# A change to a kernel

A Trainium2 kernel in raw Bass. Each change is traced through the code before it is run; then its result is given, and at the end why.

## The inputs

From the reference program:

~~~python
kernel_name = 'mk_seq_postln_d1_jaxref_r8_00a292'
~~~

The reference program's inputs, by name, type and shape:

~~~text
L0_attn_x: float32 [8, 512, 128]
L0_attn_W_in: float32 [128, 288]
L0_attn_w_conv: float32 [4, 1, 288]
L0_attn_b_conv: float32 [288]
L0_attn_theta: float32 [1, 1, 32, 4, 4]
L0_attn_decay_slopes: float32 [28]
L0_attn_anchor_slopes: float32 [4]
L0_attn_score_scale: float32 [32]
L0_attn_deriv_logits: float32 [3]
L0_attn_norm_scale: float32 [32]
L0_attn_W_re: float32 [16, 4]
L0_attn_W_im: float32 [16, 4]
L0_attn_W_out: float32 [128, 128]
L0_ffn_Wqkv: float32 [6, 128, 3072]
L0_ffn_q_scale: float32 [6, 64]
L0_ffn_k_scale: float32 [6, 64]
L0_ffn_Wo: float32 [6, 1024, 128]
L0_ffn_ln_g: float32 [6, 128]
L0_ffn_ln_b: float32 [6, 128]
L0_ffn_W1: float32 [6, 128, 682]
L0_ffn_b1: float32 [6, 682]
L0_ffn_W2: float32 [6, 341, 128]
L0_ffn_b2: float32 [6, 128]
~~~

## The kernel

This version passes the check below. Parts that the changes do not touch are left out, as marked.

~~~python
from contextlib import ExitStack
import numpy as np
import concourse.bass as bass
from concourse import mybir
F32 = mybir.dt.float32
BF16 = mybir.dt.bfloat16
F32R = mybir.dt.float32r
I32 = mybir.dt.int32
ALU = mybir.AluOpType
ACT = mybir.ActivationFunctionType
AX = mybir.AxisListType
P = 128
B, L, D = 8, 512, 128
TILES = L // P
# ... lines 15 to 21 left out
DEPTH, HEADS, DH, WIN = 6, 16, 64, 32
DEPTH_RUN = DEPTH
INNER = HEADS * DH
PAIRS = HEADS // 2
HID = int(D * 4 * 2 / 3)
CHUNKS = [(c, min(P, HID - c)) for c in range(0, HID, P)]
PAD = WIN + 1
# ... lines 29 to 31 left out
def constants():
    f = np.float32
    ident = np.eye(P, dtype=f)
# ... lines 35 to 41 left out
    half = np.arange(0, DH, 2, dtype=f)
# ... lines 43 to 63 left out
        self.sem, self.names, self.at = sem, names, 0
# ... lines 65 to 76 left out
    def __init__(self, sem, per=1):
        self.sem, self.per = sem, per
# ... lines 79 to 95 left out
def state_space_layer(nc, a, XT, X1T, ident):
    ORDER = [c + 4 * i for c in range(4) for i in range(2)]
    with ExitStack() as ctx:
        def sb(name, shape, dt=F32):
            return ctx.enter_context(nc.sbuf_tensor("a_" + name, shape, dt))
        def sem(name):
            return ctx.enter_context(nc.semaphore("a_" + name))
        bank = [ctx.enter_context(nc.psum_tensor(f"a_bank{i}", [P, 512], F32)) for i in range(8)]
# ... lines 104 to 107 left out
        top, weights, total = sb("top", [P, 1]), sb("weights", [P, 3]), sb("total", [P, 1])
# ... lines 109 to 158 left out
        PROJ, VALUES, SPREAD, OUT = {2: 0, 0: 1, 1: 0}, 1, 2, 3
        CUM, MAPPED, SQUARES = [4, 5], 6, 7
# ... lines 161 to 341 left out
        def _(act):
# ... lines 343 to 346 left out
            act.activation(soft[:, 1:2], soft[:, 0:1], ACT.Exp, scale=-1.0).then_inc(scalar_ready, 1)
# ... lines 348 to 350 left out
            act.activation(time_w[:, :], time_w[:, :], ACT.Exp, scale=-1.0).then_inc(scalar_ready, 1)
# ... lines 352 to 413 left out
        def _(pe):
# ... lines 415 to 420 left out
            def body(r, feat, sums, norm):
# ... lines 422 to 425 left out
                def cumulate(k):
# ... lines 427 to 429 left out
                    def products():
                        for t in range(TILES):
                            cols, rows = slice(P * t, P * t + P), slice(P * c, P * c + P)
                            mm = pe.matmul(bank[CUM[k % 2]][:, cols], moments[:, t, rows], late[:, 0:P], start=True, stop=(t == 0))
                            if t:
                                earlier = tiles_before[:, t - 2, rows] if t >= 2 else moments[:, 0, rows]
                                mm = pe.matmul(bank[CUM[k % 2]][:, cols], earlier, late[:, P:2 * P], start=False, stop=True)
# ... lines 437 to 446 left out
                def turn_tiles(name, to, source):
                    def products():
                        for t in range(TILES):
                            mm = pe.transpose(bank[to][:, P * t:P * t + P], source(t), ident[:, :])
                        return mm
                    do(name, products)
                def out_products():
                    for t in range(TILES):
                        mm = pe.matmul(bank[OUT][:, P * t:P * t + P], yg[:, P * t:P * t + P], w_out[:, :], start=True, stop=True)
# ... lines 456 to 503 left out
        def _(pool):
            pool.sem_inc(pool_s.sem, ONE)
            def body(r, feat, sums, norm):
# ... lines 507 to 512 left out
                def phases(t):
# ... lines 514 to 518 left out
                    do(f"feat_phase{t}", lambda: pool.tensor_tensor(
                        phase[:, t % 2, :].rearrange("p (c m) -> p c m", m=M), theta[:, :, :],
                        values[:, t, :].unsqueeze(2).to_broadcast([P, P, M]), ALU.mult))
# ... lines 522 to 529 left out
                for i in range(2):
                    after(dve_s, f"feat_im{i + 1}")
                    first = tiles_before[:, 0, :] if i else moments[:, 0, :]
                    do(f"feat_before{i}", lambda: pool.tensor_tensor(tiles_before[:, i, :], first, moments[:, i + 1, :], ALU.add), True)
            rounds(pool, body)
def attention_layers(nc, a, XT, ident):
    with ExitStack() as ctx:
        def sb(name, shape, dt=F32):
            return ctx.enter_context(nc.sbuf_tensor("b_" + name, shape, dt))
        def event(name, per=1):
            return Event(ctx.enter_context(nc.semaphore("b_" + name)), per)
        proj = [ctx.enter_context(nc.psum_tensor(f"b_proj{i}", [P, 512], F32)) for i in range(2)]
        scores = ctx.enter_context(nc.psum_tensor("b_scores", [P, 2, 512], F32))
        turned = [ctx.enter_context(nc.psum_tensor(f"b_turned{i}", [P, 4, P], F32)) for i in range(2)]
        mix = ctx.enter_context(nc.psum_tensor("b_mix", [P, 2, 512], F32))
        wqk = sb("wqk", [P, 2 * INNER])
        w_hi, w_lo = sb("w_hi", [P, 2 * INNER], F32R), sb("w_lo", [P, 2 * INNER], F32R)
        wvT, wo = sb("wvT", [DH, HEADS, D]), sb("wo", [DH, HEADS, D])
        wvo = sb("wvo", [P, HEADS, D])
        w1_wide = 2 * HID + P - CHUNKS[-1][1]
        w1_hi, w1_lo = sb("w1_hi", [P, w1_wide], F32R), sb("w1_lo", [P, w1_wide], F32R)
        w2 = sb("w2", [P, len(CHUNKS), D])
        vectors, vec = sb("vectors", [P, DEPTH, 9]), sb("vec", [P, 9])
        B1, B1_GATE, LN_G, LN_B, B2 = 0, 3, 6, 7, 8
        rope, qk_scale = sb("rope", [P, TILES, 2, 2, DH]), sb("qk_scale", [P, 2, 2, DH])
        table = sb("table", [P, TILES, 2, 2, DH])
# ... lines 556 to 578 stand in the diff
        fixed_made, tables_made, vec_made = event("fixed_made", 3), event("tables_made"), event("vec_made")
        b2_made = event("b2_made")
        weights_split = event("weights_split", 8)
# ... lines 582 to 588 stand in the diff
        squares_summed = event("squares_summed", 4)
        norm_step = event("norm_step", 4)
        logged, rooted = event("logged"), event("rooted")
        rope_summed, normed = event("rope_summed", 4), event("normed", 4)
        qk_turned, qk_placed = event("qk_turned", 4), event("qk_placed", 4)
        carried = event("carried")
        scored = event("scored", 2)
# ... lines 596 to 602 stand in the diff
        f_staged, f_turned, f_copied = event("f_staged"), event("f_turned"), event("f_copied")
        f_norm_step, f_normed = event("f_norm_step", 4), event("f_normed")
        f_back, f_scaled = event("f_back"), event("f_scaled", 2)
        f_low = event("f_low")
        w1_split = event("w1_split", 2)
        f_gate, f_value = event("f_gate", 3), event("f_value", 3)
        gated, hidden = event("gated", 3), event("hidden", 3)
# ... lines 610 to 615 stand in the diff
        def lags(t, prev, new):
            return new, (new or t < 1) and (prev or t >= 1), (new or t < 2) and (prev or t >= 2)
        def norm_columns(prev, t, cur, n, it):
            return slice(0 if cur else 32, 32 + TILES if prev and t == 3 else 32), n if cur else it * TILES
# ... lines 620 to 645 left out
        def _(sp):
# ... lines 647 to 650 left out
            with sp.Fori(0, DEPTH_RUN) as layer:
# ... lines 652 to 657 left out
                wait(sp, wvo_made, layer - 1)
                sp.dma_start(wvT[:, :, :], one(a["WvT"]).rearrange("o p h n -> p (o h) n")).then_inc(wvo_loaded.sem, 16)
                sp.dma_start(wo[:, :, :], one(a["Wo"]).rearrange("o (h p) n -> p (o h) n", p=DH)).then_inc(wvo_loaded.sem, 16)
                wait(sp, weights_split, layer)
                sp.dma_start(wqk[:, 0:2 * HID], one(a["W1"]).rearrange("o p n -> p (o n)")).then_inc(w1_loaded.sem, 16)
                wait(sp, f_out, layer * B - 1)
                sp.dma_start(w2[:, 0:2, :], a["W2"][bass.ds(layer, 1), 0:2 * P].rearrange("o (c p) n -> p (o c) n", p=P)).then_inc(w2_loaded.sem, 16)
# ... lines 665 to 671 stand in the diff
                dve.sem_inc(ev.sem, 2 * ev.per)
            for x in (w1_hi, w1_lo):
                dve.memset(x[:, 2 * HID:].bitcast(F32), 0.0)
# ... lines 675 to 678 left out
            dve.tensor_copy(ident16[:, :], ident[:, :])
            dve.tensor_copy(mask[:, :, :], mask32[:, :, :]).then_inc(fixed_made.sem, 1)
            def make_vec(layer):
                rd = layer * B - 1
                for ev in (hidden, f_scaled, gated):
                    wait(dve, ev, rd)
# ... lines 685 to 690 left out
            def body(layer, it, s, before, older, first, new, ahead, following, second=False):
                prev = before is not None
                if first:
                    dve.wait_ge(qkv_loaded.sem, layer * 16 + 16)
                    wait(dve, qk_projected, it * TILES - 1)
                    for j in range(4):
                        cols = slice(512 * j, 512 * j + 512)
# ... lines 698 to 701 left out
                    wait(dve, rotated, it * TILES - 1)
                    for q in range(2):
                        for c in range(2):
                            tb = dve.tensor_tensor(table[:, :, q, c, :], rope[:, :, q, c, :],
                                                   qk_scale[:, q, c, :].unsqueeze(1).to_broadcast([P, TILES, DH]), ALU.mult)
                    tb.then_inc(tables_made.sem, 1)
                    wait(dve, tables_made, layer)
                    if not prev:
                        make_vec(layer)
                        make_b2(layer)
                for t in range(TILES):
# ... lines 713 to 718 stand in the diff
                            at = PAD + P * ((t - 3) % TILES)
                            x = at_slot(slice(0, P), s if t >= 3 else before)[:, at:at + P]
                            dve.tensor_tensor(x, x, mix[:, 0, 0:P], ALU.add).then_inc(attn_added.sem, 1)
                    if cur:
# ... lines 723 to 729 stand in the diff
                            dve.tensor_tensor(qk[:, i, j, :].rearrange("p (h c d) -> p h c d", c=2, d=DH // 2), heads, cos, ALU.mult)
                            wait(dve, rope_summed, n - 1, j)
# ... lines 732 to 740 stand in the diff
                        for k in range(TILES):
                            st = dve.bn_stats(stats[:, k, :], xn[:, k, :])
                        st.then_inc(f_norm_step.sem, 1)
# ... lines 744 to 749 left out
                        dve.tensor_scalar(ss[:, 32:], mv[:, :, 1], LN_EPS, None, ALU.add).then_inc(f_norm_step.sem, 1)
                        wait(dve, f_norm_step, it - 1, 2)
                    if cur or prev and t == 3:
                        x, y, h = ss[:, cols], inv[:, i, cols], half[:, cols]
                        dve.scalar_tensor_tensor(out=x, in0=x, scalar=1e-24, in1=x, op0=ALU.max, op1=ALU.max).then_inc(norm_step.sem, 1)
                    add_attention()
                    if older is not None and t == 0:
                        wait(dve, f_out, it - 2)
                        z = at_slot(slice(0, P), older)[:, PAD:]
                        dve.scalar_tensor_tensor(out=z, in0=mix[:, 1, :], scalar=b2[:, 0:1], in1=z,
                                                 op0=ALU.add, op1=ALU.add).then_inc(f_added.sem, 1)
                        if second:
                            wait(dve, f_added, it - 2)
                            make_b2(layer)
# ... lines 764 to 773 stand in the diff
                        wait(dve, norm_step, round, 1)
                        dve.tensor_tensor(h, h, x, ALU.mult).then_inc(norm_step.sem, 1)
                        wait(dve, norm_step, round, 2)
                        dve.scalar_tensor_tensor(out=y, in0=h, scalar=1.5, in1=y, op0=ALU.add, op1=ALU.mult).then_inc(norm_step.sem, 1)
                    if prev and t == 3:
# ... lines 779 to 784 stand in the diff
                        wait(dve, f_value, it - 1, c)
                        dve.scalar_tensor_tensor(out=hid[0:rows, c, :], in0=value_in[c][0:rows], scalar=vec[0:rows, B1 + c:B1 + c + 1],
                                                 in1=hid[0:rows, c, :], op0=ALU.add, op1=ALU.mult).then_inc(hidden.sem, 1)
                    if l1:
                        for j in range(2):
                            wait(dve, top_found, n - 1, j)
                            wait(dve, p_turned, n - 2)
                            dve.tensor_tensor(half_heads(prob, j), s3[j], wide(top, j), ALU.subtract).then_inc(subtracted.sem, 1)
                    if l1:
                        for j in range(2):
                            wait(dve, exped, n - 1, j)
                            if j == 0:
                                wait(dve, weighed, n - 2)
                            dve.tensor_reduce(half_heads(total, j), half_heads(prob, j), AX.X, ALU.add).then_inc(totalled.sem, 1)
                        wait(dve, totalled, n - 1)
                        dve.reciprocal(total[:, :], total[:, :]).then_inc(inverted.sem, 1)
                        wait(dve, inverted, n - 1)
                    if prev and t == 3:
                        wait(dve, f_scaled, it - 1)
# ... lines 804 to 810 left out
                        dve.tensor_copy(w1_hi[:, 0:2 * HID], wqk[:, 0:2 * HID]).then_inc(w1_split.sem, 1)
                        wait(dve, w1_split, layer, 0)
                        dve.tensor_tensor(w1_lo[:, 0:2 * HID], wqk[:, 0:2 * HID], w1_hi[:, 0:2 * HID].bitcast(F32), ALU.subtract).then_inc(w1_split.sem, 1)
# ... lines 814 to 820 stand in the diff
            def body(layer, it, s, before, older, first, new, ahead, following, second=False):
                prev = before is not None
                for t in range(TILES):
                    cur, l1, l2 = lags(t, prev, new)
                    n = it * TILES + t
# ... lines 826 to 832 stand in the diff
                            ch = slice(DH * h, DH * h + DH)
                            at = PAD - WIN + P * (t % TILES) - h
                            cp = act.activation(xs[ch, t % 2, :], at_slot(ch, s)[:, at:at + WIN + P], ACT.Identity)
                        cp.then_inc(staged.sem, 1)
                        wait(act, staged, n, 0)
                        act.activation(x_hi[:, t % 2, :], xs[:, t % 2, WIN:], ACT.Identity).then_inc(staged.sem, 1)
                    def square(j, t):
                        n = it * TILES + t
                        wait(act, qk_projected, n, j)
                        wait(act, squares_summed, n - 1, j)
                        act.activation(sq[:, j, :], proj[j % 2][:, :], ACT.Square).then_inc(squared.sem, 1)
                    def place_qk(p):
                        o, j = (t - 1) % 2, TURNS[p]
                        wait(act, qk_turned, n - 1, p)
                        pairs = slice(4 * (j % 2), 4 * (j % 2) + 4)
                        if j < 2:
                            cp = act.activation(qT[:, pairs, :], turned[j % 2][:, :, :], ACT.Identity)
                        else:
                            for h in range(2):
# ... lines 852 to 864 stand in the diff
                        act.activation(hid[0:rows, c, :], gate_in[c][0:rows], ACT.Gelu,
                                       bias=vec[0:rows, B1_GATE + c:B1_GATE + c + 1]).then_inc(gated.sem, 1)
                    if cur and t == 0 and not ahead:
                        stage(0, s)
                        square(0, 0)
                        square(1, 0)
                    if l1:
                        place_qk(0)
                        place_qk(1)
                    if cur and t < TILES - 1:
                        stage(t + 1, s)
                    elif cur and following is not None:
                        stage(TILES, following)
                    if cur:
                        square(2, t)
                        square(3, t)
                    if prev and t == 3:
                        wait(act, f_turned, it - 1)
                        act.activation(xn[:, :, :].rearrange("p t d -> p (t d)"), mix[:, 1, :], ACT.Identity).then_inc(f_copied.sem, 1)
# ... lines 884 to 893 stand in the diff
                        act.activation(log[:, cols], ss[:, cols], ACT.Ln).then_inc(logged.sem, 1)
                        wait(act, logged, round)
                        wait(act, normed, round - 2)
                        act.activation(inv[:, i, cols], log[:, cols], ACT.Exp, scale=-0.5).then_inc(rooted.sem, 1)
                    if l1:
                        o = (t - 1) % 2
                        wait(act, qk_placed, n - 1)
                        act.activation(kT[:, 1 - o, :, :, 0:WIN].rearrange("p c n t -> p (c n) t"),
                                       kT[:, o, :, :, P:].rearrange("p c n t -> p (c n) t"), ACT.Identity).then_inc(carried.sem, 1)
                    if prev and t == 3:
                        wait(act, f_norm_step, it - 1)
# ... lines 905 to 935 stand in the diff
                        for h in range(2):
                            ch = slice(DH * h, DH * h + DH)
                            cp = act.activation(xf[ch, :], at_slot(ch, before)[:, PAD - h:PAD - h + L], ACT.Identity)
                        cp.then_inc(f_staged.sem, 1)
                    if prev and t == 3:
                        open_gate(0)
                        open_gate(1)
                        if cur and following is not None:
                            square(0, t + 1)
                            square(1, t + 1)
                        open_gate(2)
                        act.preload_act_table_set("natural_log_exp_and_others")
                    if first and t == 2:
                        for j in range(4):
                            wait(act, wvo_made, layer, j)
                            act.activation(wvo[:, 4 * j:4 * j + 4, :], turned[j % 2][:, :, :], ACT.Identity).then_inc(wvo_placed.sem, 1)
# ... lines 952 to 958 stand in the diff
                    n, i = it * TILES + t, t % 2
                    wait(pool, staged, n)
                    wait(pool, qk_projected, n - 2)
# ... lines 962 to 973 stand in the diff
                        if j == 1 and (t < TILES - 1 or following is not None):
                            stage_low(t + 1)
                    wait(pool, norm_step, n)
                    for j in TURNS:
                        wait(pool, rope_summed, n, j)
                        x = qk[:, i, j, :].rearrange("p (h d) -> p h d", d=DH)
                        pool.tensor_tensor(x, x, inv[:, i, 8 * j:8 * j + 8].unsqueeze(2).to_broadcast([P, 8, DH]),
                                           ALU.mult).then_inc(normed.sem, 1)
                def weigh(n):
                    wait(pool, inverted, n - 1)
                    for j in range(2):
                        x = prob[:, 8 * j:8 * j + 8, :]
                        pool.tensor_tensor(x, x, total[:, 8 * j:8 * j + 8].unsqueeze(2).to_broadcast([P, 8, 2 * WIN]),
                                           ALU.mult).then_inc(weighed.sem, 1)
                for t in range(TILES):
                    cur, l1, _ = lags(t, prev, new)
                    n = it * TILES + t
                    i = t % 2
                    if cur and t == 0 and not ahead:
                        stage_low(0)
                    if cur:
                        prepare(t, n, i)
                    if l1:
                        weigh(n)
# ... lines 998 to 1004 stand in the diff
            def body(layer, it, s, before, older, first, new, ahead, following, second=False):
                prev = before is not None
                for t in range(TILES):
                    cur, l1, l2 = lags(t, prev, new)
                    n = it * TILES + t
                    l3 = (new or t < 3) and (prev or t >= 3)
                    i = t % 2
                    def project(j, t):
                        n, i = it * TILES + t, t % 2
                        cols = slice(512 * j, 512 * j + 512)
                        if first and t == 0:
# ... lines 1016 to 1027 stand in the diff
                    def turn_qk(p):
                        j = TURNS[p]
# ... lines 1030 to 1039 stand in the diff
                            wait(pe, wvo_placed, layer, 2 + p)
# ... lines 1041 to 1056 stand in the diff
                            wait(pe, carried, n - 2)
                        wait(pe, qk_placed, n - 1, 2 + j)
                        wait(pe, subtracted, n - 2, j)
                        if prev and t == 0:
                            wait(pe, (gated, hidden)[j], it - 2, 2)
                        pe.matmul(scores[:, j, :], ident16[:, :], mask[:, 0 if t == 1 else 1, :],
                                  start=True, stop=False, skip_group_check=True)
                        for c in range(4):
                            for w in range(TILES):
                                q = slice(WIN * w, WIN * w + WIN)
                                mm = pe.matmul(scores[q, j, P * c:P * c + P].rearrange("p (n k) -> p n k", n=2), qT[:, 4 * j + c, q],
                                               kT[:, (t - 1) % 2, 4 * j + c, :, WIN * w:WIN * w + 2 * WIN],
                                               start=False, stop=True, skip_group_check=True)
                        mm.then_inc(scored.sem, 1)
# ... lines 1071 to 1077 stand in the diff
                        if h and c == PAIRS - 1:
                            mm.then_inc(attn_projected.sem, 1)
                    def feed():
                        wait(pe, w1_split, layer - 1 if first else layer)
                        wait(pe, f_scaled, it - 1, 0)
                        wait(pe, subtracted, n - 1 if l1 else it * TILES - 1)
# ... lines 1084 to 1090 stand in the diff
                            for out, at in ((gate_in[c], HID + c0), (value_in[c], c0)):
                                pe.matmul(out, w1_hi[:, at:at + P], xn_hi[:, :], start=True, stop=False)
                                pe.matmul(out, w1_lo[:, at:at + P], xn_hi[:, :], start=False, stop=False)
# ... lines 1094 to 1099 left out
                    if cur and t == 0 and not ahead:
                        project(0, 0)
                        project(1, 0)
                    if l1:
# ... lines 1104 to 1107 left out
                    if older is not None and t == 0:
                        wait(pe, placed, n - 3 if l3 else (it - 1) * TILES - 1)
                        pe.wait_ge(w2_loaded.sem, (layer - 1 if first or second else layer) * 32 + 32)
                        for c, (c0, rows) in enumerate(CHUNKS):
                            wait(pe, hidden, it - 2, c)
                            mm = pe.matmul(mix[:, 1, :], w2[0:rows, c, :], hid[0:rows, c, :], start=(c == 0), stop=(c == 2))
                        mm.then_inc(f_out.sem, 1)
                    if prev and t == 3:
                        wait(pe, f_staged, it - 1)
                        wait(pe, placed, n - 3 if l3 else it * TILES - 1)
                        for k in range(TILES):
                            mm = pe.transpose(mix[:, 1, P * k:P * k + P], xf[:, P * k:P * k + P], ident[:, :])
                        mm.then_inc(f_turned.sem, 1)
                    if cur:
                        project(2, t)
                        project(3, t)
                    if l1:
                        turn_qk(2)
# ... lines 1126 to 1171 stand in the diff
                        pe.wait_ge(wvo_loaded.sem, layer * 32 + 32)
# ... lines 1173 to 1182 stand in the diff
            rounds(pe, body)
def final_norm(nc, a, XT, X1T, ident, out):
    with ExitStack() as ctx:
        def sb(name, shape, dt=F32):
            return ctx.enter_context(nc.sbuf_tensor("c_" + name, shape, dt))
        def sem(name):
            return ctx.enter_context(nc.semaphore("c_" + name))
        bank = [ctx.enter_context(nc.psum_tensor(f"c_bank{i}", [P, TILES, D], F32)) for i in range(2)]
        total, tok = sb("total", [P, 2, L]), sb("tok", [P, 2, TILES, D])
        stats, mv = sb("stats", [P, TILES, 6]), sb("mv", [P, TILES, 2])
        dev, eps, pause = sb("dev", [P, TILES]), sb("eps", [P, 1]), sb("pause", [P, 1])
        added, turned, deviation = sem("added"), sem("turned"), sem("deviation")
# ... lines 1195 to 1200 left out
        def _(dve):
            dve.sem_inc(steps.sem, ONE + len(steps.names))
            dve.memset(eps[:, :], LN_EPS)
            with dve.Fori(0, B // 2) as s2:
# ... lines 1205 to 1208 left out
                for q in range(2):
                    s = s2 * 2 + q
                    dve.wait_ge(turned, s + 3)
# ... lines 1212 to 1223 left out
        def _(pool):
            pool.sem_inc(turned, 2)
            with pool.Fori(0, B // 2) as s2:
                for q in range(2):
                    s = s2 * 2 + q
                    pool.wait_ge(turned, s + 1)
                    pool.tensor_tensor(total[:, q, :], XT[:, bass.ds(s, 1), PAD:].rearrange("p o t -> p (o t)"),
                                       X1T[:, bass.ds(s, 1), :].rearrange("p o t -> p (o t)"), ALU.add).then_inc(added, 1)
# ... lines 1232 to 1238 left out
        def _(pe):
            with pe.Fori(0, B // 2) as s2:
                for q in range(2):
# ... lines 1242 to 1244 left out
                    for t in range(TILES):
                        mm = pe.transpose(bank[q][:, t, :], total[:, q, P * t:P * t + P], ident[:, :])
                    mm.then_inc(turned, 1)
# ... lines 1248 to 1258 left out
def build(nc, a, out, layers=True):
    with ExitStack() as ctx:
        XT = ctx.enter_context(nc.sbuf_tensor("XT", [P, B, SPAN], F32))
        X1T = ctx.enter_context(nc.sbuf_tensor("X1T", [P, B, L], F32))
        ident = ctx.enter_context(nc.sbuf_tensor("ident", [P, P], F32))
# ... lines 1264 to 1299 left out
~~~

## The check

Each version is built for the chip and then run in the instruction-level simulator with its race detector on. The run must end, and the outputs must be finite and agree with the reference within bounds. A version can fail by a data race, a semaphore race, a deadlock, NaN or inf, wrong values, a read of memory that it has not written, or a refusal by the build. The simulator fills memory that was never written with NaN and refuses most reads of bytes that still belong to an earlier tile.

## Change 1, to the kernel above

~~~diff
--- before.py
+++ after.py
@@ -556,23 +556,21 @@
         mask = sb("mask", [P, 2, 512], BF16)
         ident16 = sb("ident16", [P, P], BF16)
         xs = sb("xs", [P, 2, WIN + P])
-        doubled = sb("doubled", [P, 2, TILES, 2, 2 * WIN])
         x_hi, x_lo = sb("x_hi", [P, 2, P], F32R), sb("x_lo", [P, 2, P], F32R)
-        keys = sb("keys", [P, TILES, TILES, D])
+        keys = sb("keys", [P, TILES, 2, D])
         sq = sb("sq", [P, 4, 512])
         qk, other = sb("qk", [P, 2, 4, 512]), sb("other", [P, 4, 512])
         ss, inv, half = sb("ss", [P, 32 + TILES]), sb("inv", [P, 2, 32 + TILES]), sb("half", [P, 32 + TILES])
         log = sb("log", [P, 32 + TILES])
         qT, kT = sb("qT", [P, PAIRS, P]), sb("kT", [P, 2, PAIRS, 2, WIN + P])
         top, total = sb("top", [P, HEADS]), sb("total", [P, HEADS])
-        prob, probT = sb("prob", [P, HEADS, 2 * WIN]), sb("probT", [P, PAIRS, P])
+        prob, probT = sb("prob", [P, HEADS, 2 * WIN]), sb("probT", [P, HEADS, 2, WIN])
         y = sb("y", [P, PAIRS, 2, P])
         xn_hi, xn_lo = sb("xn_hi", [P, L], F32R), sb("xn_lo", [P, L], F32R)
         hid = sb("hid", [P, 3, L])
         mask32 = hid[:, 0:2, :]
         xf, xn, xnT = hid[:, 0, :], hid[:, 1, :].rearrange("p (t d) -> p t d", d=D), hid[:, 2, :]
         stats, mv = sb("stats", [P, TILES, 6]), sb("mv", [P, TILES, 2])
-        pool_pause = sb("pool_pause", [P, 1])
         pause, shift, b2 = sb("pause", [P, 1]), sb("shift", [P, TILES]), sb("b2", [P, 1])
         fixed_loaded, qkv_loaded, scale_loaded = event("fixed_loaded"), event("qkv_loaded"), event("scale_loaded")
         wvo_loaded, w1_loaded, w2_loaded = event("wvo_loaded"), event("w1_loaded"), event("w2_loaded")
@@ -582,7 +580,6 @@
         wvo_made, wvo_placed = event("wvo_made", 4), event("wvo_placed", 4)
         staged = event("staged", 2)
         low_staged = event("low_staged")
-        tokens_doubled = event("tokens_doubled")
         qk_projected = event("qk_projected", 4)
         squared = event("squared", 4)
         rotated = event("rotated", 4)
@@ -596,7 +593,7 @@
         top_found, subtracted = event("top_found", 2), event("subtracted", 2)
         exped = event("exped", 2)
         totalled, inverted, weighed = event("totalled", 2), event("inverted"), event("weighed", 2)
-        p_turned, p_placed = event("p_turned", 2), event("p_placed", 2)
+        p_turned = event("p_turned", 2)
         keys_turned, keys_placed = event("keys_turned"), event("keys_placed")
         mixed, placed = event("mixed", 4), event("placed", 4)
         attn_projected, attn_added = event("attn_projected"), event("attn_added")
@@ -610,6 +607,7 @@
         f_out, f_added = event("f_out"), event("f_added")
         flat = lambda x: x[:, :, :].rearrange("p c t -> p (c t)")
         gate_in = [scores[:, 0, :], flat(turned[0]), scores[:, 0, :]]
+        windows = [flat(turned[0]), flat(turned[1]), mix[:, 0, :], mix[:, 1, :]]
         value_in = [scores[:, 1, :], flat(turned[1]), scores[:, 1, :]]
         def wait(engine, ev, rounds, part=None):
             engine.wait_ge(ev.sem, ev.value(rounds, part))
@@ -665,7 +663,7 @@
                 sp.dma_start(w2[0:CHUNKS[2][1], 2, :], a["W2"][bass.ds(layer, 1), 2 * P:HID].rearrange("o p n -> p (o n)")).then_inc(w2_loaded.sem, 16)
         @blk.vector
         def _(dve):
-            credit = (rotated, squares_summed, norm_step, top_found, subtracted, totalled, inverted,
+            credit = (rotated, squares_summed, norm_step, top_found, subtracted, p_turned, totalled, inverted,
                       attn_added, f_norm_step, hidden, f_added, tables_made, vec_made, b2_made, fixed_made,
                       weights_split, w1_split, f_low)
             for ev in credit:
@@ -713,6 +711,12 @@
                     cur, l1, l2 = lags(t, prev, new)
                     n = it * TILES + t
                     i = t % 2
+                    def turn_probabilities():
+                        wait(dve, mixed, n - 3)
+                        for j in range(2):
+                            wait(dve, weighed, n - 2, j)
+                            dve.transpose(probT[:, 8 * j:8 * j + 8, :, :].rearrange("p h b q -> p (h b q)"),
+                                          prob[:, 8 * j:8 * j + 8, :].rearrange("p h k -> p (h k)")).then_inc(p_turned.sem, 1)
                     def add_attention():
                         if (new or t < 3) and (prev or t >= 3):
                             wait(dve, attn_projected, n - 3)
@@ -723,7 +727,7 @@
                         wait(dve, qk_turned, n - 2)
                         for j in range(4):
                             kind = j // 2
-                            wait(dve, squared, n, j)
+                            wait(dve, qk_projected, n, j)
                             heads = proj[j % 2][:, :].rearrange("p (h c d) -> p h c d", c=2, d=DH // 2)
                             cos = table[:, t, kind, 0, :].rearrange("p (c d) -> p c d", c=2).unsqueeze(1).to_broadcast([P, 8, 2, DH // 2])
                             sin = table[:, t, kind, 1, :].rearrange("p (c d) -> p c d", c=2).unsqueeze(1).to_broadcast([P, 8, 2, DH // 2])
@@ -732,9 +736,14 @@
                             dve.tensor_tensor(other[:, j, :].rearrange("p (h c d) -> p h c d", c=2, d=DH // 2),
                                               heads[:, :, ::-1, :], sin, ALU.mult).then_inc(rotated.sem, 1)
                             for k in (() , (0, 1), (), (2, 3))[j]:
+                                wait(dve, squared, n, k)
                                 dve.tensor_reduce(ss[:, 8 * k:8 * k + 8], sq[:, k, :].rearrange("p (h d) -> p h d", d=DH),
                                                   AX.X, ALU.add).then_inc(squares_summed.sem, 1)
+                            if l2 and j == 1:
+                                turn_probabilities()
                         wait(dve, squares_summed, n)
+                    elif l2:
+                        turn_probabilities()
                     cols, round = norm_columns(prev, t, cur, n, it)
                     if prev and t == 3:
                         wait(dve, f_copied, it - 1)
@@ -764,10 +773,11 @@
                     half_heads = lambda x, j: x[:, 8 * j:8 * j + 8]
                     wide = lambda x, j: half_heads(x, j).unsqueeze(2).to_broadcast([P, 8, 2 * WIN])
                     s3 = [scores[:, j, :].rearrange("p (h k) -> p h k", k=2 * WIN) for j in range(2)]
+                    def find_top(j):
+                        wait(dve, scored, n - 1, j)
+                        dve.tensor_reduce(half_heads(top, j), s3[j], AX.X, ALU.max).then_inc(top_found.sem, 1)
                     if l1:
-                        for j in range(2):
-                            wait(dve, scored, n - 1, j)
-                            dve.tensor_reduce(half_heads(top, j), s3[j], AX.X, ALU.max).then_inc(top_found.sem, 1)
+                        find_top(0)
                     if cur or prev and t == 3:
                         wait(dve, rooted, round)
                         dve.scalar_tensor_tensor(out=h, in0=y, scalar=-0.5, in1=y, op0=ALU.mult, op1=ALU.mult).then_inc(norm_step.sem, 1)
@@ -779,6 +789,8 @@
                         wait(dve, norm_step, round, 3)
                         dve.scalar_tensor_tensor(out=shift[:, :], in0=mv[:, :, 0], scalar=-1.0, in1=inv[:, i, 32:],
                                                  op0=ALU.mult, op1=ALU.mult).then_inc(f_norm_step.sem, 1)
+                    if l1:
+                        find_top(1)
                     def hide(c):
                         rows = CHUNKS[c][1]
                         wait(dve, gated, it - 1, c)
@@ -814,7 +826,7 @@
             rounds(dve, body)
         @blk.scalar
         def _(act):
-            for ev in (staged, logged, rooted, squared, qk_placed, carried, exped, p_placed, keys_placed, placed, wvo_placed, f_staged, f_copied, f_normed, f_scaled, gated):
+            for ev in (staged, logged, rooted, squared, qk_placed, carried, exped, keys_placed, placed, wvo_placed, f_staged, f_copied, f_normed, f_scaled, gated):
                 act.sem_inc(ev.sem, 2 * ev.per)
             act.preload_act_table_set("natural_log_exp_and_others")
             wait(act, fixed_made, 0)
@@ -826,7 +838,7 @@
                     i = t % 2
                     def stage(t, s):
                         n = it * TILES + t
-                        wait(act, tokens_doubled, n - 2)
+                        wait(act, keys_turned, n - 2)
                         wait(act, low_staged, n - 2)
                         wait(act, qk_projected, n - 2)
                         for h in range(2):
@@ -852,13 +864,12 @@
                                 ch = slice(DH * h, DH * h + DH)
                                 cp = act.activation(kT[ch, o, pairs, h, WIN:], turned[j % 2][ch, :, :], ACT.Identity)
                         cp.then_inc(qk_placed.sem, 1)
-                    def place(j):
-                        wait(act, mixed, n - 2, j)
-                        if j == 0:
+                    def place(w):
+                        wait(act, mixed, n - 2, w)
+                        if w == 0:
                             wait(act, attn_projected, n - 3)
-                        w0, h = 2 * (j // 2), j % 2
-                        act.activation(y[:, :, h, WIN * w0:WIN * w0 + 2 * WIN].rearrange("p c (w q) -> p w c q", q=WIN),
-                                       mix[:, h, :].rearrange("p (w c q) -> p w c q", w=2, q=WIN), ACT.Identity).then_inc(placed.sem, 1)
+                        act.activation(y[:, :, :, WIN * w:WIN * w + WIN].rearrange("p c h q -> p (c h) q"),
+                                       windows[w].rearrange("p (c q) -> p c q", q=WIN), ACT.Identity).then_inc(placed.sem, 1)
                     def open_gate(c):
                         rows = CHUNKS[c][1]
                         wait(act, f_gate, it - 1, c)
@@ -884,10 +895,9 @@
                     if l1:
                         place_qk(2)
                         place_qk(3)
-                    if l2:
-                        for j in range(2):
-                            wait(act, p_turned, n - 2, j)
-                            act.activation(probT[:, 4 * j:4 * j + 4, :], turned[j][:, :, :], ACT.Identity).then_inc(p_placed.sem, 1)
+                    if cur:
+                        wait(act, keys_turned, n)
+                        act.activation(keys[:, t, :, :].rearrange("p b d -> p (b d)"), mix[:, 0, P:3 * P], ACT.Identity).then_inc(keys_placed.sem, 1)
                     if cur or prev and t == 3:
                         cols, round = norm_columns(prev, t, cur, n, it)
                         wait(act, norm_step, round, 0)
@@ -905,31 +915,37 @@
                         for k in range(TILES):
                             cp = act.activation(xn[:, k, :], xn[:, k, :], ACT.Identity, scale=inv[:, i, 32 + k:33 + k], bias=shift[:, k:k + 1])
                         cp.then_inc(f_normed.sem, 1)
-                    if l2:
-                        place(0)
-                        place(1)
                     def scale_norm(x):
                         wait(act, f_back, it - 1)
                         act.activation(x, flat(turned[1]), ACT.Identity, scale=vec[:, LN_G:LN_G + 1],
                                        bias=vec[:, LN_B:LN_B + 1]).then_inc(f_scaled.sem, 1)
+                    def exp(j):
+                        wait(act, subtracted, n - 1, j)
+                        act.activation(prob[:, 8 * j:8 * j + 8, :], prob[:, 8 * j:8 * j + 8, :], ACT.Exp).then_inc(exped.sem, 1)
                     if prev and t == 3:
+                        if l2:
+                            place(0)
+                            place(1)
+                        if l1:
+                            exp(0)
                         scale_norm(xn_hi[:, :])
-                    if l1:
-                        for j in range(2):
-                            wait(act, subtracted, n - 1, j)
-                            act.activation(prob[:, 8 * j:8 * j + 8, :], prob[:, 8 * j:8 * j + 8, :], ACT.Exp).then_inc(exped.sem, 1)
-                    if cur and (t < TILES - 1 or following is not None) and not (prev and t == 3):
-                        square(0, t + 1)
-                        square(1, t + 1)
-                    if cur:
-                        wait(act, keys_turned, n)
-                        act.activation(keys[:, t, :, :].rearrange("p w d -> p (w d)"), flat(turned[0]), ACT.Identity).then_inc(keys_placed.sem, 1)
-                    if prev and t == 3:
+                        if l1:
+                            exp(1)
                         scale_norm(xnT)
                         act.preload_act_table_set("gelu_and_others")
-                    if l2:
-                        place(2)
-                        place(3)
+                        if l2:
+                            place(2)
+                            place(3)
+                    else:
+                        if l1:
+                            exp(0)
+                            exp(1)
+                        if l2:
+                            for w in range(TILES):
+                                place(w)
+                        if cur and (t < TILES - 1 or following is not None):
+                            square(0, t + 1)
+                            square(1, t + 1)
                     if prev and t == 2:
                         wait(act, attn_added, it * TILES - 1)
                         wait(act, f_out, it - 2)
@@ -952,7 +968,7 @@
             rounds(act, body)
         @blk.gpsimd
         def _(pool):
-            for ev in (low_staged, tokens_doubled, rope_summed, normed, weighed):
+            for ev in (low_staged, rope_summed, normed, weighed):
                 pool.sem_inc(ev.sem, 2 * ev.per)
             def body(layer, it, s, before, older, first, new, ahead, following, second=False):
                 def stage_low(t):
@@ -962,12 +978,6 @@
                     pool.tensor_tensor(x_lo[:, i, :], xs[:, i, WIN:], x_hi[:, i, :].bitcast(F32), ALU.subtract).then_inc(low_staged.sem, 1)
                 prev = before is not None
                 def prepare(t, n, i):
-                    wait(pool, keys_turned, n - 2)
-                    pool.tensor_tensor(pool_pause[:, :], ident[:, 0:1], ident[:, 0:1], ALU.add)
-                    for w in range(TILES):
-                        tokens = xs[:, i, WIN * w:WIN * w + 2 * WIN].unsqueeze(1).to_broadcast([P, 2, 2 * WIN])
-                        cp = pool.tensor_copy(doubled[:, i, w, :, :], tokens)
-                    cp.then_inc(tokens_doubled.sem, 1)
                     for j in range(4):
                         wait(pool, rotated, n, j)
                         pool.tensor_tensor(qk[:, i, j, :], qk[:, i, j, :], other[:, j, :], ALU.add).then_inc(rope_summed.sem, 1)
@@ -998,7 +1008,7 @@
             rounds(pool, body)
         @blk.tensor
         def _(pe):
-            for ev in (qk_projected, qk_turned, scored, p_turned, keys_turned, mixed, attn_projected, wvo_made,
+            for ev in (qk_projected, qk_turned, scored, keys_turned, mixed, attn_projected, wvo_made,
                        f_turned, f_back, f_gate, f_value, f_out):
                 pe.sem_inc(ev.sem, 2 * ev.per)
             wait(pe, fixed_made, 0)
@@ -1016,12 +1026,11 @@
                             wait(pe, weights_split, layer, 2 * j + 1)
                         if j == 0:
                             wait(pe, low_staged, n)
-                        if j >= 2:
-                            wait(pe, rotated, n, j - 2)
-                        elif j == 1:
-                            wait(pe, rotated, n - 1, 3)
-                        else:
-                            wait(pe, rotated, n - 1, 2)
+                        for ev in (rotated, squared):
+                            if j >= 2:
+                                wait(pe, ev, n, j - 2)
+                            else:
+                                wait(pe, ev, n - 1, j + 2)
                         pe.matmul(proj[j % 2][:, :], x_hi[:, i, :], w_hi[:, cols], start=True, stop=False)
                         pe.matmul(proj[j % 2][:, :], x_hi[:, i, :], w_lo[:, cols], start=False, stop=False)
                         pe.matmul(proj[j % 2][:, :], x_lo[:, i, :], w_hi[:, cols], start=False, stop=True).then_inc(qk_projected.sem, 1)
@@ -1030,10 +1039,8 @@
                         wait(pe, normed, n - 1, p)
                         if p >= 2:
                             wait(pe, qk_placed, n - 1, p - 2)
-                        elif p == 0:
-                            wait(pe, keys_placed, n - 1)
                         elif l3:
-                            wait(pe, p_placed, n - 3)
+                            wait(pe, placed, n - 3, p)
                         if p < 2 and prev and t == 0:
                             wait(pe, (gated, hidden)[p], it - 2, 1)
                         if p < 2 and first and t == 3:
@@ -1041,16 +1048,13 @@
                         for c in range(4):
                             mm = pe.transpose(turned[j % 2][:, c, :], qk[:, (t - 1) % 2, j, P * c:P * c + P], ident[:, :])
                         mm.then_inc(qk_turned.sem, 1)
-                    def mix_windows(w0):
-                        for w in (w0, w0 + 1):
-                            for h in range(2):
-                                half = slice(DH * h, DH * h + DH)
-                                if w0 and w == w0:
-                                    wait(pe, placed, n - 2, h)
-                                mm = pe.matmul(mix[:, h, 256 * (w - w0):256 * (w - w0) + 256].rearrange("p (c q) -> p c q", q=WIN),
-                                               keys[half, (t - 2) % TILES, w, :], probT[half, :, WIN * w:WIN * w + WIN],
-                                               start=True, stop=True)
-                                if w > w0:
+                    def mix_windows():
+                        for b in range(2):
+                            for w in range(TILES):
+                                q = slice(WIN * w, WIN * w + WIN)
+                                mm = pe.matmul(windows[w].rearrange("p (h q) -> p h q", q=WIN), keys[q, (t - 2) % TILES, b, :],
+                                               probT[q, :, b, :], start=(b == 0), stop=(b == 1))
+                                if b:
                                     mm.then_inc(mixed.sem, 1)
                     def score(j):
                         if j == 0:
@@ -1071,7 +1075,7 @@
                     def map_heads(h, pairs=range(PAIRS)):
                         if first and t == 3:
                             wait(pe, wvo_placed, layer)
-                        wait(pe, placed, n - 3, 2 + h)
+                        wait(pe, placed, n - 3)
                         for c in pairs:
                             mm = pe.matmul(mix[:, 0, 0:P], wvo[:, 2 * c + h, :], y[:, c, h, :],
                                            start=(h == 0 and c == 0), stop=(h == 1 and c == PAIRS - 1))
@@ -1084,7 +1088,6 @@
                         for c, (c0, _) in enumerate(CHUNKS):
                             if c == 1:
                                 wait(pe, f_scaled, it - 1)
-                                wait(pe, keys_placed, n if new else it * TILES - 1)
                             if c == 2:
                                 wait(pe, gated, it - 1, 0)
                                 wait(pe, hidden, it - 1, 0)
@@ -1126,46 +1129,33 @@
                         turn_qk(3)
                     if l3:
                         map_heads(1)
-                    if l2:
-                        for j in range(2):
-                            wait(pe, weighed, n - 2, j)
-                            wait(pe, qk_placed, n - 1 if l1 else n - 2, 2 + j)
-                            for c in range(4):
-                                pr = prob[:, 8 * j + 2 * c:8 * j + 2 * c + 2, :].rearrange("p h k -> p (h k)")
-                                mm = pe.transpose(turned[j][:, c, :], pr, ident[:, :])
-                            mm.then_inc(p_turned.sem, 1)
+                    if cur:
+                        wait(pe, staged, n, 0)
+                        for b in range(2):
+                            mm = pe.transpose(mix[:, 0, P + P * b:2 * P + P * b], xs[:, i, WIN * b:WIN * b + P], ident[:, :])
+                        mm.then_inc(keys_turned.sem, 1)
                     if l1:
                         score(0)
                         score(1)
                     if l2:
-                        wait(pe, p_placed, n - 2)
-                        wait(pe, keys_placed, n - 2)
+                        wait(pe, p_turned, n - 2)
+                        wait(pe, keys_placed, n if cur else n - 2)
                         wait(pe, attn_added, n - 3)
                         if prev and t == 3:
                             wait(pe, f_copied, it - 1)
                         if older is not None and t == 0:
                             wait(pe, f_added, it - 2)
-                        mix_windows(0)
+                        mix_windows()
                     if cur and (t < TILES - 1 or following is not None):
                         project(0, t + 1)
                         project(1, t + 1)
-                    if cur:
-                        wait(pe, tokens_doubled, n)
-                        if l2:
-                            wait(pe, p_placed, n - 2, 0)
-                        elif l1:
-                            wait(pe, qk_placed, n - 1, 2)
-                        for w in range(TILES):
-                            mm = pe.transpose(turned[0][:, w, :], doubled[:, i, w, :, :].rearrange("p r k -> p (r k)"), ident[:, :])
-                        mm.then_inc(keys_turned.sem, 1)
                     if prev and t == 3:
                         wait(pe, f_normed, it - 1)
-                        wait(pe, p_placed, n - 2 if l2 else it * TILES - 1)
+                        if l2:
+                            wait(pe, placed, n - 2, 1)
                         for k in range(TILES):
                             mm = pe.transpose(turned[1][:, k, :], xn[:, k, :], ident[:, :])
                         mm.then_inc(f_back.sem, 1)
-                    if l2:
-                        mix_windows(2)
                     if prev and t == 3:
                         feed()
                     if first and t == 2:
@@ -1173,10 +1163,8 @@
                         for j in range(4):
                             if j >= 2:
                                 wait(pe, wvo_placed, layer, j - 2)
-                            elif j == 0:
-                                wait(pe, keys_placed, n)
                             else:
-                                wait(pe, p_placed, n - 2)
+                                wait(pe, placed, n - 2, j)
                             for c in range(4):
                                 mm = pe.matmul(turned[j % 2][:, c, :], wvT[:, 4 * j + c, :], wo[:, 4 * j + c, :], start=True, stop=True)
                             mm.then_inc(wvo_made.sem, 1)
~~~

### Trace

1. Hunks in the diff's order.
 - SBUF: `doubled` and `pool_pause` go, `keys` becomes `[P, TILES, 2, D]`, and `probT` becomes `[P, HEADS, 2, WIN]`.
 - Events: `tokens_doubled` and `p_placed` go.
 - `windows` names four PSUM banks: turned0, turned1, mix0, mix1.
 - DVE: it takes the `p_turned` credit and gains `turn_probabilities`. The rotation waits on `qk_projected`, and the reductions wait on `squared`. `find_top` is split.
 - ACT: `stage` waits on `keys_turned`, `place(w)` works per window, the key copy reads `mix[:, 0, P:3 * P]`, and the exp/place/square order changes.
 - Pool: the doubling is removed.
 - PE: `project` waits on `rotated` and `squared`. `turn_qk` waits on `placed`. There are two key transposes, one `mix_windows`, and changed waits in `map_heads`, `feed`, f_back and wvo.

2. Space. `keys` falls from 8192 to 4096 bytes per partition. `doubled` (2*4*2*64*4 = 4096) goes. `probT` stays at 16*2*32*4 = 4096. The total shrinks.

3. Does the Vector transpose give the right layout? The Trainium skill says this path transposes 32x32 blocks. The input per j is [128, 512], with free blocks (h, b). Block (w, h, b) gives probT[32w+k, h, b, q] = prob[32w+q, h, 32b+k]. Keys: the transpose of `xs[:, i, WIN*b:WIN*b+P]` puts xs column 32b+32w+k on partition 32w+k. Window w reads columns 32w to 32w+63, so b=0 and b=1 cover it. The product over k, summed over b, is the wanted mix. Heads run as 8j+2c+n in the scores. `(h q)` goes to y `(c h)` with strides 2P and P, and wvo is indexed 2c+h, which agrees.

4. Are the mix matmuls legal? K=32 at partitions 0, 32, 64 and 96, M=128, N=16*32=512, which is one bank. Row tile w writes only bank `windows[w]`, so different row tiles never share a bank. b=0 starts and b=1 stops per bank. `mixed` rises in the order w=0..3 at b=1, and `place(w)` waits on part w.

5. Credits. `p_turned` now rises on DVE, has per 2, and is in DVE's credit list and out of PE's. At n=1 the subtract waits round -1, which the two credit rounds meet. At n=2 the first `turn_probabilities` waits mixed round -1 and weighed round 0. Pool's weigh(1) at step 1 gives the latter.

6. Could step n lock? DVE rotates j=0,1, then needs weighed n-2 (Pool step n-1) and mixed n-3 (PE step n-1). PE's project(2) needs rotated and squared n,0, both earlier. ACT copies keys after place_qk(3), and PE issues those turns before the key transposes. mix_windows needs p_turned n-2 and keys_placed n, and neither needs mixed n-2. At t=3 ACT runs f_copied, key copy, Ln/Exp, f_normed, place(0), place(1), exp(0), scale. DVE's find_top(0) needs scored, which PE posts before mix_windows. No cycle appears.

7. Buffer reuse.
 - probT: rewritten after mixed n-3.
 - prob: DVE transposes n-2 before it subtracts n-1, and waits p_turned.
 - keys slot t: last used by mix_windows at step n-2, before PE posts keys_turned n.
 - xs slot: stage(n+1) waits keys_turned n-1, low_staged and qk_projected.
 - y: place(0) waits attn_projected n-3.

8. PSUM turned banks. mix_windows overwrites them after score has waited qk_placed n-1 parts 2 and 3. The next turn_qk(p) waits placed n-3, p. The pairing with bank p matches the `(gated, hidden)[p]` wait. f_back waits placed n-2,1. In a drain (l2 false at t=3) f_normed follows the t=1 placements on ACT's FIFO. feed's turned0 is covered by f_scaled, which ACT posts after place(0). The wvo products wait placed n-2, j. All are closed.

9. Mix banks. f_turned and f_out wait placed n-3. mix_windows waits attn_added n-3, f_copied and f_added. map_heads waits all of placed n-3 and finishes its sum before the key transposes clear any bits. Columns 0:128 and 128:384 are disjoint.

10. Does anything order the key transposes against DVE's `x, x, mix[:, 0, 0:P]`? PE waits only `staged` before them. DVE may be reading bank mix0 at that time, and ACT's key copy may overlap that read too. No line orders these bank accesses, though the bytes are disjoint. The Trainium skill's PSUM page states that two engines on one bank and quadrant at once collide even at disjoint columns.

11. Same question for proj: DVE now waits only `qk_projected`, while ACT's Square reads the same bank. Read with read has no data hazard, yet the same page counts it as a collision. PE's overwrite waits for both readers. These two places are the remaining exposure. They depend on timing, and on whether the check flags bank use beyond overlapping bytes.

12. Table sets and values. Exp runs before the gelu preload. Window 0 of the first tile reads the same xs columns as the removed doubling did, so no new unwritten byte is read.

13. Weighing. Layout, counts, byte-level reuse and progress all close. The riskiest access is the key transpose into mix0 beside DVE's attention read. Its bytes are separated by columns, and the full-bank rewrite is closed by `wait(pe, attn_added, n - 3)`. The bank overlap remains the one way to fail, as B. A pass is forecast by a narrow margin.

Verdict before the run: it passes the check (chance of passing: 57 in 100).

### Result

The version failed with a data race.

~~~text
PsumBankConflict: PSUM bank conflict (core 0): DVE READ(b_proj0) and the earlier Activation READ(b_proj0) both use PSUM bank 0, partitions 0-31, and nothing orders them: the earlier instruction is Activation instruction #312 and engine DVE is only synchronized with Activation instructions through #311.
Prior Instruction I-5337 : ACT Activation wait:S[b_squares_summed]>=5 out=[dt.float32@b_sq_set:[[2048, 128], [1, 512]]] in=[dt.float32@b_proj0_set:[[512, 128], [1, 512]], 0, 1, 0] func=ActivationFunctionType.Square  update:S[b_squared]++1
Current Instruction I-2372 : DVE TensorTensor wait:S[b_qk_projected]>=9 out=[dt.float32@b_qk_set:[[4096, 128], [1, 512]]] in=[dt.float32@b_proj0_set:[[512, 128], [1, 512]], dt.float32@b_table_set:[[1024, 128], [0, 8], [1, 64]]] op=AluOpType.mult 
~~~

## Trying a fix

Step 11 found it: `b_qk_projected`>=9 (eight credits plus one) releases I-2372's read of `b_proj0` beside Square I-5337, both tile 0, j=0. A repair must order DVE behind `squared`. Step 10's mix0 overlap is the same slip; the patch has the key transposes follow `attn_added`.

~~~diff
--- before.py
+++ after.py
@@ -728,5 +728,5 @@
                         for j in range(4):
                             kind = j // 2
-                            wait(dve, qk_projected, n, j)
+                            wait(dve, squared, n, j)
                             heads = proj[j % 2][:, :].rearrange("p (h c d) -> p h c d", c=2, d=DH // 2)
                             cos = table[:, t, kind, 0, :].rearrange("p (c d) -> p c d", c=2).unsqueeze(1).to_broadcast([P, 8, 2, DH // 2])
@@ -1131,4 +1131,6 @@
                         map_heads(1)
                     if cur:
+                        if l3:
+                            wait(pe, attn_added, n - 3)
                         wait(pe, staged, n, 0)
                         for b in range(2):
~~~

DVE reads each projection bank only after its Square, and PE already waits for both readers. The new `attn_added` wait puts the key transposes, and ACT's key copy behind them, after DVE's mix0 read. Neither wait closes a cycle: squares 2 and 3 precede the key copy, and `add_attention` precedes `find_top`, `Ln` and `score` results. Semaphore counts and space are unchanged. Bank conflicts or deadlocks resting on left-out lines remain the risk. Chance of passing: 77 in 100.

The patched version passed the check.

The pass confirms that the message's pair is ordered; the patched version was not run on a chip. The patch cures the fault and gives up the overlap of each Square with the rotation's reads. The cause's "must order DVE behind `squared`" is too strong: an order in either direction separates the reads. The `if l3:` hunk, which mends step 10's overlap, was not tested alone. The later `wait(dve, squared, n, k)` is now redundant.

## Why change 1 failed

The deciding rule is on the Trainium skill's PSUM page: two engines on one bank and quadrant at once collide, read against read included. Before the change, `wait(dve, squared, n, j)` kept the rotation behind Square, and the key transposes wrote `turned[0]`, away from the attention sum. On a chip, overlapping reads raise `PSUM_COLLISION` and mostly return wrong data.

The trace in hindsight. Step 11 reached the pair and cited the rule, then left open "whether the check flags bank use beyond overlapping bytes". That doubt did not fit: both instructions read the same 512 columns of `b_proj0`. "They depend on timing" was also wrong for this check, which reports that nothing orders the two reads, whatever their timing.

Step 13 called the `mix` access the riskiest and forecast a pass. Its statement that the bytes there are separated by columns is true, but by the page cited in step 10 it does not make the access safe. The step forecast a pass with that overlap open. By calling it the one way to fail, the step also dropped step 11's pair on `proj`, which is the pair that the message reports.

Step 10's finding was sound by the printed code, though the message does not report it. In the patched version PE waits `attn_added` before the key transposes, and ACT's key copy follows them through `keys_turned`.

To carry over. When a change replaces a wait on another reader's event with a wait on the producer's event, or moves a write into a PSUM bank that others use, list every engine that reads or writes that bank. Then find an order, by one wait or a chain of waits, between accesses of different engines that share a quadrant. An unordered pair of that kind is already the fault, even when both accesses are reads.
